# Start-up reordering: the Wq/Wk product over eight PSUM banks, the first transposes and bias terms moved later, x loads and expert-weight casts re-paced

A Trainium2 kernel in raw Bass for eight cores, reviewed for correctness before it was run.

## The reference

~~~python
import numpy as np
import jax
import jax.numpy as jnp
def _softmax(x, axis=-1):
    return jax.nn.softmax(x, axis=axis)
def _gelu(x):
    return jax.nn.gelu(x, approximate=True)
def _silu(x):
    return jax.nn.silu(x)
def _sigmoid(x):
    return jax.nn.sigmoid(x)
def _layernorm(x, axis=-1, eps=1e-5):
    m = jnp.mean(x, axis=axis, keepdims=True)
    v = jnp.var(x, axis=axis, keepdims=True)
    return (x - m) / jnp.sqrt(v + eps)
def _scatter_add(tgt, idx, src, axis=0):
    return tgt.at[idx].add(src)
def _segment_sum(src, seg, n):
    return jax.ops.segment_sum(src, seg, n)
kernel_name = 'mk_prb_d1_jaxref_1024_598236'
def setup_inputs(seed: int = 0):
    np.random.seed(seed)
    _w = jnp.asarray
    def _L0_attn_setup():
        import jax, jax.numpy as jnp
        import numpy as np
        D = 1024
        key = jax.random.key(seed)
        ks = jax.random.split(key, 7)
        s = D ** (-0.5)
        return {'x': jax.random.normal(ks[0], (8, 2048, D), dtype=jnp.float32), 'Wq': jax.random.normal(ks[1], (D, D), dtype=jnp.float32) * s, 'bq': jax.random.normal(ks[2], (D,), dtype=jnp.float32) * 0.01, 'Wk': jax.random.normal(ks[3], (D, D), dtype=jnp.float32) * s, 'bk': jax.random.normal(ks[4], (D,), dtype=jnp.float32) * 0.01, 'Wv': jax.random.normal(ks[5], (D, D), dtype=jnp.float32) * s, 'bv': jax.random.normal(ks[6], (D,), dtype=jnp.float32) * 0.01}
    _L0_attn_in = _L0_attn_setup()
    def _L0_ffn_setup():
        import jax, jax.numpy as jnp
        import numpy as np
        B, S, H, E = (2, 8192, 1024, 8)
        SCALE = 0.5
        key = jax.random.key(seed)
        k1, k2 = jax.random.split(key)
        x = jax.random.normal(k1, (B, S, H), dtype=jnp.float32)
        gate_w = jax.random.normal(k2, (E, H), dtype=jnp.float32) * 0.02
        coeff = SCALE * (1.0 + 0.05 * jnp.arange(E, dtype=jnp.float32))
        expert_w = coeff[:, None, None] * jnp.eye(H, dtype=jnp.float32)
        return {'x': x, 'gate_w': gate_w, 'expert_w': expert_w}
    _L0_ffn_in = _L0_ffn_setup()
    _d = {
        "L0_attn_x": _L0_attn_in["x"],
        "L0_attn_Wq": _L0_attn_in["Wq"],
        "L0_attn_bq": _L0_attn_in["bq"],
        "L0_attn_Wk": _L0_attn_in["Wk"],
        "L0_attn_bk": _L0_attn_in["bk"],
        "L0_attn_Wv": _L0_attn_in["Wv"],
        "L0_attn_bv": _L0_attn_in["bv"],
        "L0_ffn_gate_w": _L0_ffn_in["gate_w"],
        "L0_ffn_expert_w": _L0_ffn_in["expert_w"],
    }
    _x0 = _d["L0_attn_x"]
    _d["L0_attn_x"] = jax.random.normal(jax.random.fold_in(jax.random.key(seed), 1), (8, 4096, 1024), dtype=_x0.dtype)
    del _x0
    return _d
def reference(L0_attn_x, L0_attn_Wq, L0_attn_bq, L0_attn_Wk, L0_attn_bk, L0_attn_Wv, L0_attn_bv, L0_ffn_gate_w, L0_ffn_expert_w):
    def _L0_attn_ref(x, Wq, bq, Wk, bk, Wv, bv):
        import jax, jax.numpy as jnp
        import numpy as np
        D = 1024
        scale = x.shape[-1] ** (-0.5)
        Q = jnp.einsum('bsd,de->bse', x, Wq.T) + bq
        K = jnp.einsum('bsd,de->bse', x, Wk.T) + bk
        V = jnp.einsum('bsd,de->bse', x, Wv.T) + bv
        scores = jnp.einsum('bqd,bkd->bqk', Q, K) * scale
        attn = jax.nn.softmax(scores, axis=-1)
        return jnp.einsum('bqk,bkd->bqd', attn, V)
    def _L0_ffn_ref(x, gate_w, expert_w):
        import jax, jax.numpy as jnp
        import numpy as np
        B, S, H, E = (2, 8192, 1024, 8)
        SCALE = 0.5
        scores = jnp.einsum('bsh,eh->bse', x, gate_w)
        chosen = jnp.argmax(scores, axis=-1)
        onehot = jax.nn.one_hot(chosen, gate_w.shape[0], dtype=x.dtype)
        expert_out = jnp.einsum('bsh,efh->bsef', x, expert_w)
        return x + jnp.einsum('bsef,bse->bsf', expert_out, onehot)
    x = L0_attn_x
    xn = _layernorm(x, axis=-1)
    x = x + _L0_attn_ref(xn, L0_attn_Wq, L0_attn_bq, L0_attn_Wk, L0_attn_bk, L0_attn_Wv, L0_attn_bv) + _L0_ffn_ref(xn, L0_ffn_gate_w, L0_ffn_expert_w)
    return x
~~~

## The kernel before

This version passed the check below.

Parts that the change does not touch are left out, as marked.

~~~python
import contextlib
import numpy as np
import ml_dtypes
import concourse.bass as bass
import concourse.mybir as mybir
from concourse.bass_utils import run_bass_kernel_spmd
F32 = mybir.dt.float32
BF16 = mybir.dt.bfloat16
U32 = mybir.dt.uint32
Act = mybir.ActivationFunctionType
Alu = mybir.AluOpType
AX = mybir.AxisListType.X
D = 1024
NDC = 8
E = 8
C_ONE, C_ZERO, C_EPS = range(3)
CONST_VALS = [1.0, 0.0, 1e-5]
KB = 1024
NXR = 11
NRING = 20
NPR = 6
LAG = 20
def build_nc(S=4096):
    NT = S // 128
    NW = S // 512
    NQS = S // 256
    HP = NT // 2
    G = HP * NQS
    ND = G // 2
    NCT = NT + E - 1
    NGR = 3 * NCT
    EST = 160
    NPC = 4 * E
    nc = bass.Bass("TRN2", target_bir_lowering=False)
    x_h = nc.dram_tensor("x", [S, D], F32, kind="ExternalInput").ap()
    wq_h = nc.dram_tensor("wq", [D, D], F32, kind="ExternalInput").ap()
    wk_h = nc.dram_tensor("wk", [D, D], F32, kind="ExternalInput").ap()
    wvT_h = nc.dram_tensor("wvT", [D, D], F32, kind="ExternalInput").ap()
    ewl_h = nc.dram_tensor("ewl", [E * 2 * 128, 4096], F32, kind="ExternalInput").ap()
    gw_h = nc.dram_tensor("gw", [E, D], F32, kind="ExternalInput").ap()
    bqc_h = nc.dram_tensor("bqc", [128, 8], F32, kind="ExternalInput").ap()
    bkc_h = nc.dram_tensor("bkc", [128, 8], F32, kind="ExternalInput").ap()
    bv_h = nc.dram_tensor("bv", [1, D], F32, kind="ExternalInput").ap()
    cst_h = nc.dram_tensor("cst", [128, 8], F32, kind="ExternalInput").ap()
    i8_h = nc.dram_tensor("i8", [128, 8], F32, kind="ExternalInput").ap()
    idmb_h = nc.dram_tensor("idmb", [128, 128], BF16, kind="ExternalInput").ap()
    rc_h = nc.dram_tensor("rc", [128, 3 * NCT + 129], F32, kind="ExternalInput").ap()
    uo_h = nc.dram_tensor("uo", [128, 256], BF16, kind="ExternalInput").ap()
    out_h = nc.dram_tensor("out", [S + 256, D], F32, kind="ExternalOutput").ap()
    s_QT = nc.dram_tensor("s_QT", [NQS, 128, NDC * 256], BF16, kind="Internal").ap()
    s_V = nc.dram_tensor("s_V", [HP, 128, 2 * D], BF16, kind="Internal").ap()
    s_xnb = nc.dram_tensor("s_xnb", [S, D], BF16, kind="Internal").ap()
    s_w = nc.dram_tensor("s_w", [E * 2 * 128, 4096], BF16, kind="Internal").ap()
    gwrep = [bass.AP(gw_h.tensor, D * e, [[0, 128], [1, D]]) for e in range(E)]
    bvrep = bass.AP(bv_h.tensor, 0, [[0, 128], [1, D]])
    with contextlib.ExitStack() as _es:
        def sb(name, shape, dt):
            return _es.enter_context(nc.sbuf_tensor(name, shape, dt))
        def sem(name):
            return _es.enter_context(nc.semaphore(name))
        def at(name, shape, dt, kb):
            return nc.alloc_sbuf_tensor_at(name, shape, dt, offset=int(kb * KB) - 64)
        consts = sb("consts", [128, 8], F32)
# ... lines 64 to 83 left out
        KT = at("KT", [128, NDC * S], BF16, 20)
        gwb = at("gwb", [128, 4 * D], F32, 84)
        junk0 = at("junk0", [128, D], BF16, 100)
        junk1 = at("junk1", [128, D], BF16, 102)
        wv_b = at("wv_b", [128, NDC * D], BF16, 104)
        m_sb = at("m_sb", [128, NDC * D], BF16, 120)
        wq_b = at("wq_b", [128, NDC * D], BF16, 136)
        qt_sb = at("qt_sb", [128, 2 * 2 * NDC * 256], BF16, 136)
        wk_b = at("wk_b", [128, NDC * D], BF16, 152)
        xr = [at(f"xr{p}", [128, D], F32, kb) for p, kb in enumerate(
            [192, 196, 200, 168, 172, 220, 176, 180, 184, 188, 216])]
# ... lines 95 to 100 left out
        shift = at("shift", [128, 256], F32, 119)
        vr = [at(f"vr{k}", [128, 2 * D], BF16, 120 + 4 * k if k < 4 else 192 + 4 * k)
              for k in range(6)]
        o_sb = at("o_sb", [128, 2 * D], F32, 136)
# ... lines 105 to 125 left out
        qb = [qb0, qb1]
        junk = [junk0, junk1]
        ld_c = sem("ld_c")
        ld_x = [sem(f"ld_x{p}") for p in range(4)]
        ld_xp = [sem(f"ld_xp{p}") for p in range(NXR)]
        ld_wv = [sem(f"ld_wv{p}") for p in range(NDC)]
        ld_wqk = [sem(f"ld_wqk{p}") for p in range(NDC)]
        ld_bq = sem("ld_bq")
        ld_g = [sem(f"ld_g{p}") for p in range(4)]
        dv_br = sem("dv_br")
        dv_k = sem("dv_k")
        dv_c = sem("dv_c")
# ... lines 138 to 145 left out
        dv_s = sem("dv_s")
        dv_d = sem("dv_d")
        dv_g = sem("dv_g")
        dv_h = sem("dv_h")
# ... lines 150 to 156 left out
        ac_v = sem("ac_v")
        ac_m = sem("ac_m")
        ac_b = sem("ac_b")
        ac_q = sem("ac_q")
        ac_c = sem("ac_c")
# ... lines 162 to 166 left out
        pe_m = sem("pe_m")
        pe_b = sem("pe_b")
        pe_q = sem("pe_q")
        pe_s = sem("pe_s")
# ... lines 171 to 196 left out
        def cc(j):
            return consts[:, j:j + 1]
        with contextlib.ExitStack() as _ps:
            pA = _ps.enter_context(nc.psum_tensor("pA", [128, 1024], F32))
            pB = _ps.enter_context(nc.psum_tensor("pB", [128, 1024], F32))
            pS0 = _ps.enter_context(nc.psum_tensor("pS0", [128, 512], F32))
            pS1 = _ps.enter_context(nc.psum_tensor("pS1", [128, 512], F32))
            pM = _ps.enter_context(nc.psum_tensor("pM", [128, 512], F32))
            pL = _ps.enter_context(nc.psum_tensor("pL", [128, 512], F32))
            blk = _ps.enter_context(nc.Block("main"))
            pO = [pA, pB]
            pS = [pS0, pS1]
            pT = [pM[:].bitcast(BF16), pL[:].bitcast(BF16)]
            pMb = pM[:].bitcast(BF16)
            pLb = pL[:].bitcast(BF16)
            KT_v = KT[:].rearrange("p (c s) -> p c s", c=NDC)
            ring_v = ring[:].rearrange("p (r k q) -> p r k q", r=NRING // 2, k=4)
            def m_bank(j):
                b = j % 6
                return pS[b - 4][:] if b >= 4 else pO[b // 2][:, (b % 2) * 512:
                                                              (b % 2 + 1) * 512]
            def q_bank(w, dt):
                return pO[dt % 2][:, 0:512] if w == NW - 1 else pS[dt % 2][:]
            def kp(g):
                s, h = divmod(g, HP)
                return h if s % 2 == 0 else HP - 1 - h
            v_place, v_count, v_load = [], [], []
            n_loads = [0] * 6
            for gg in range(G):
                ss, hh = divmod(gg, HP)
                n_pl = 6 if ss < 8 or (ss == 8 and hh < 6) else 4
                v_place.append(kp(gg) % n_pl)
                v_load.append(ss == 0 or hh >= (6 if ss <= 8 else 4))
                n_loads[v_place[gg]] += v_load[gg]
                v_count.append(n_loads[v_place[gg]])
            def group_step(n):
                return EST + (n * 15) // 16
            def groups_at(st):
                return [n for n in range(NGR) if group_step(n) == st]
            def xr_t(i):
                return xr[i % NXR][:]
            dot_seq = ([(i, e) for e in range(4) for i in range(4)]
                       + [(i, e) for i in range(4, NT - 4) for e in range(4)]
                       + [(i, e) for e in range(4) for i in range(NT - 4, NT)])
            def xnb_t(i):
                return xnb[:, (i % 2) * D:(i % 2 + 1) * D]
            def ring_p(g):
                return ring[:, (g % NRING) * 512:(g % NRING + 1) * 512]
            def ring_d(d):
                r = d % (NRING // 2)
                return ring[:, r * 1024:(r + 1) * 1024]
            def pr_p(j):
                return pr[:, (j % NPR) * 512:(j % NPR + 1) * 512]
            @blk.sync
            def _(sy):
                sy.dma_start(consts[:], cst_h).then_inc(ld_c, 16)
                sy.dma_start(identb[:], idmb_h).then_inc(ld_c, 16)
                def x_load(i):
                    sy.dma_start(xr_t(i), x_h[i * 128:(i + 1) * 128, :]
                                 ).then_inc(ld_x[i], 16)
                def n_store(i):
                    sy.wait_ge(ac_n, i + 1)
                    sy.dma_start(s_xnb[i * 128:(i + 1) * 128, :], xnb_t(i)
                                 ).then_inc(st_n[i % 2], 16)
                def v_store(j):
                    sy.wait_ge(ac_v, 2 * j + 2)
                    sy.dma_start(s_V[j], vt[:, (j % 2) * 2 * D:(j % 2 + 1) * 2 * D]
                                 ).then_inc(st_v[j % 2], 16)
                def q_store(w):
                    sy.wait_ge(ac_q, 8 * w + 8)
                    sy.dma_start(s_QT[2 * w:2 * w + 2].rearrange("b p f -> p b f"),
                                 qt_sb[:, ((w + 1) % 2) * 4096:((w + 1) % 2 + 1) * 4096]
                                 .rearrange("p (b f) -> p b f", b=2)
                                 ).then_inc(st_q[w % 2], 16)
                x_load(0)
                x_load(1)
                sy.wait_ge(ld_wqk[4], 32)
                x_load(2)
                x_load(3)
                for i in range(4):
                    n_store(i)
                for i in range(NT):
                    if i + 4 < NT:
                        n_store(i + 4)
                    if i % 2 == 1:
                        v_store(i // 2)
                    if i % 4 == 3 and i >= 7:
                        q_store(i // 4 - 1)
                    if i == 28:
                        sy.wait_ge(dv_d, 22)
                        sy.wait_ge(ac_n, 22)
                        sy.wait_ge(st_q[0], 16)
                        sy.dma_start(qb[0][:], s_QT[0]).then_inc(ld_q[0], 16)
                for p in range(2):
                    sy.wait_ge(st_n[p], 16 * (NT // 2))
# ... lines 292 to 298 left out
                for jj in range(G):
# ... lines 300 to 303 left out
                    if v_load[jj]:
                        back = 6 if s < 8 else 4
                        if jj >= back:
                            sy.wait_ge(pe_p, jj - back + 1)
                        sy.dma_start(vr[v_place[jj]][:], s_V[kp(jj)]
                                     ).then_inc(ld_v[v_place[jj]], 16)
                    if jj == 3:
                        sy.wait_ge(dv_d, 28)
                        sy.wait_ge(ac_n, 28)
                        sy.dma_start(rc[:], rc_h).then_inc(ld_rc, 16)
# ... lines 314 to 317 left out
            def _(g):
                for dc in range(NDC):
                    g.dma_start(wq_b[:, dc * D:(dc + 1) * D],
                                wq_h[dc * 128:(dc + 1) * 128, :]).then_inc(ld_wqk[dc], 16)
                    g.dma_start(wk_b[:, dc * D:(dc + 1) * D],
                                wk_h[dc * 128:(dc + 1) * 128, :]).then_inc(ld_wqk[dc], 16)
                    if dc == 0:
                        g.dma_start(bqb[:], bqc_h).then_inc(ld_bq, 16)
                        g.dma_start(bkb[:], bkc_h).then_inc(ld_bq, 16)
                for dc in range(NDC):
                    g.dma_start(wv_b[:, dc * D:(dc + 1) * D],
                                wvT_h[dc * 128:(dc + 1) * 128, :]).then_inc(ld_wv[dc], 16)
                def x_load(i):
                    if i >= NXR:
                        g.wait_ge(dv_d, i - NXR + 1)
                        g.wait_ge(ac_n, i - NXR + 1)
                    g.dma_start(xr_t(i), x_h[i * 128:(i + 1) * 128, :]
                                ).then_inc(ld_xp[i % NXR], 16)
                def g_load(e):
                    if e >= 4:
                        g.wait_ge(dv_k, e - 3)
                    g.dma_start(gwb[:, (e % 4) * D:(e % 4 + 1) * D], gwrep[e]
                                ).then_inc(ld_g[e % 4], 16)
                x_load(4)
                g_load(0)
                x_load(5)
                g_load(1)
                x_load(6)
                g_load(2)
                x_load(7)
                g_load(3)
                for i in range(8, NXR):
                    x_load(i)
                def w_cast(k):
                    r, c = divmod(k, 2)
                    g.dma_start(s_w[r * 128:(r + 1) * 128, c * 2048:(c + 1) * 2048],
                                ewl_h[r * 128:(r + 1) * 128, c * 2048:(c + 1) * 2048]
                                ).then_inc(st_w, 16)
                for i in range(NXR, NT):
                    x_load(i)
                    if i >= 16:
                        w_cast(i - 16)
                def gx_load(i):
                    if i < 3:
                        g.wait_ge(dv_d, 23 + i)
                        g.wait_ge(ac_n, 23 + i)
                    elif i == 3:
                        g.wait_ge(st_q[0], 16 * (NW // 2))
                    else:
                        g.wait_ge(st_t[i % 4], 16 * (i // 4))
                    g.dma_start(gx[i % 4][:], x_h[i * 128:(i + 1) * 128, :]
                                ).then_inc(ld_gx[i % 4], 16)
                def t_store(i):
                    g.wait_ge(ac_x, i + 1)
                    g.dma_start(out_h[i * 128:(i + 1) * 128, :], gx[i % 4][:]
                                ).then_inc(st_t[i % 4], 16)
                def o_add(s, n_y):
                    for p in range(2):
                        if n_y > p:
                            g.wait_ge(st_y[p], 16 * ((n_y - p + 1) // 2))
# ... lines 378 to 390 left out
                        xg[ct % 2][:], None, s_xnb,
                        bass.IndirectOffsetOnAxis(perm_u[:, ct:ct + 1], 0),
                        bounds_check=last, oob_is_err=False).then_inc(ld_xg[ct % 2], 16)
                def w_gather(ct, h):
                    if ct >= 2:
                        g.wait_ge(pe_y, 2 * (ct - 2) + h + 1)
                    g.indirect_dma_start(
                        wx[ct % 2][h][:], None, s_w,
                        bass.IndirectOffsetOnAxis(wi[:, 2 * ct + h:2 * ct + h + 1], 0),
                        bounds_check=last, oob_is_err=False
                    ).then_inc(ld_w[ct % 2][h], 16)
                def y_scatter(ct, n_o):
                    if n_o > 0:
                        g.wait_ge(b_st, 32 * n_o)
                    g.wait_ge(ac_y, 2 * ct + 2)
                    g.indirect_dma_start(
                        out_h, bass.IndirectOffsetOnAxis(perm_u[:, ct:ct + 1], 0),
                        ys[ct % 2][:], None, compute_op=Alu.add).then_inc(st_y[ct % 2], 16)
                for i in range(3):
                    gx_load(i)
                for e in range(4, E):
                    g_load(e)
                n_o = 0
                for i in range(NT):
                    if 4 * i + 6 >= 16 * n_o + 43:
                        o_add(n_o, 0)
                        n_o += 1
                    t_store(i)
                    if i + 3 < NT:
                        gx_load(i + 3)
                    if i % 2 == 0:
                        w_cast(16 + i // 2)
                o_add(n_o, 0)
                n_o += 1
                g.wait_ge(dv_sl, 1)
                g.wait_ge(st_w, 16 * NPC)
                w_gather(0, 0)
                w_gather(0, 1)
                w_gather(1, 0)
                g.wait_ge(pe_p, 8 * HP + 6)
                w_gather(1, 1)
                o_add(n_o, 0)
                n_o += 1
                for p in range(4):
                    g.wait_ge(st_t[p], 16 * (NT // 4))
                g.wait_ge(dv_p, 1)
                x_gather(0)
                x_gather(1)
                for ct in range(NCT):
                    if n_o < NQS and group_step(3 * ct + 2) >= 16 * n_o + 43:
# ... lines 441 to 453 left out
            def _(v):
                def stat(i):
                    if i < 4:
                        v.wait_ge(ld_x[i], 16)
                    else:
                        v.wait_ge(ld_xp[i % NXR], 16 * (i // NXR + (i % NXR >= 4)))
                    b = bs[:, (i % 2) * 12:(i % 2 + 1) * 12]
# ... lines 461 to 469 left out
                def dot(k, i, e, src):
                    if k % 2 == 0:
                        v.drain()
                    return v.scalar_tensor_tensor(
                        junk[k % 2][:], src, mv[:, 2 * i:2 * i + 1],
                        gwb[:, (e % 4) * D:(e % 4 + 1) * D], op0=Alu.subtract,
                        op1=Alu.mult, accum_out=gd[:, i * E + e:i * E + e + 1])
                def dots(n0, n1):
                    for k in range(n0, n1):
# ... lines 479 to 482 left out
                        if e == 3:
                            o.then_inc(dv_d, 1)
                            if i == NT - 1:
                                v.drain()
                                v.memset(bs[:, 0:1], 0).then_inc(dv_k, 1)
                        elif i == NT - 1:
                            o.then_inc(dv_k, 1)
                v.wait_ge(ld_bq, 32)
                v.tensor_copy(junk0[:].rearrange("p (c k) -> p c k", c=NDC),
                              bqb[:].rearrange("p (c k) -> p c k", k=1)
                              .to_broadcast([128, NDC, 128])).then_inc(dv_br, 1)
                for j in range(3):
                    stat(2 * j)
                    stat(2 * j + 1)
                    negm(2 * j)
                    negm(2 * j + 1)
                v.wait_ge(pe_b, 1)
                for k in range(NT // 2):
                    if 2 * k + 6 < NT:
# ... lines 502 to 515 left out
                def laccum(d):
# ... lines 517 to 519 left out
                    if d % 8 == 0:
                        v.tensor_copy(lacc[:], p).then_inc(dv_a, 1)
                    else:
                        v.tensor_tensor(lacc[:], lacc[:], p, op=Alu.add).then_inc(dv_a, 1)
                    if d % 8 == 7:
# ... lines 525 to 668 left out
                def route_d():
# ... lines 670 to 676 left out
                    v.drain()
                    v.tensor_scalar(eo, eo, float(E - 1), None, op0=Alu.min)
                    v.drain()
                    v.memset(sm[:, 0:2], 0)
# ... lines 681 to 707 left out
                def route_e():
                    v.wait_ge(pe_pm, NT)
                    pt = pL[:, NCT:2 * NCT]
                    v.scalar_tensor_tensor(eo, pt, 0.0, padv, op0=Alu.is_equal, op1=Alu.mult)
                    v.tensor_copy(sm, pL[:, 0:NCT])
                    v.drain()
                    v.scalar_tensor_tensor(sm, pt, 128.0, sm, op0=Alu.mult, op1=Alu.add)
# ... lines 715 to 756 left out
            def _(s_):
                s_.wait_ge(ld_c, 32)
                def rs(j):
                    s_.wait_ge(dv_s, 2 * j + 2)
                    k = 2 * (j % 2)
                    s_.activation(lnv[:, k:k + 2],
                                  mv[:, 4 * j:4 * j + 4].rearrange("p (t k) -> p t k", k=2)
                                  [:, :, 1], Act.Ln, bias=cc(C_EPS))
                    s_.drain()
                    s_.activation(rstd[:, 2 * j:2 * j + 2], lnv[:, k:k + 2], Act.Exp,
                                  bias=cc(C_ZERO), scale=-0.5).then_inc(ac_r, 1)
                def xnorm(i):
                    s_.wait_ge(dv_nb, i + 1)
                    if i >= 2:
                        s_.wait_ge(pe_t, i - 1)
                        s_.wait_ge(st_n[i % 2], 16 * (i // 2))
                    s_.activation(xnb_t(i), xr_t(i), Act.Identity, bias=nb[:, i:i + 1],
                                  scale=rstd[:, i:i + 1]).then_inc(ac_n, 1)
                def te(i):
                    s_.wait_ge(pe_t, i + 1)
                    s_.activation(KT_v[:, :, i * 128:(i + 1) * 128],
                                  pT[i % 2].rearrange("p (c s) -> p c s", c=NDC),
                                  Act.Copy).then_inc(ac_t, 1)
                def ve(i):
                    j = i // 2
                    s_.wait_ge(pe_v, i + 1)
                    if i % 2 == 0 and j >= 2:
                        s_.wait_ge(st_v[j % 2], 16 * (j // 2))
                    o = (j % 2) * 2 * D + (i % 2) * D
                    s_.activation(vt[:, o:o + D], pO[i % 2][:], Act.Copy).then_inc(ac_v, 1)
                def me(j):
                    s_.wait_ge(pe_m, j + 1)
                    s_.activation(m_sb[:, j * 512:(j + 1) * 512], m_bank(j),
                                  Act.Copy).then_inc(ac_m, 1)
                def qe(w, dt):
                    s_.wait_ge(pe_q, 8 * w + dt + 1)
                    if dt == 0 and w >= 2:
                        s_.wait_ge(st_q[w % 2], 16 * (w // 2))
                    qv = qt_sb[:].rearrange("p (w b c q) -> p w b c q", w=2, b=2, c=NDC)
                    s_.activation(qv[:, (w + 1) % 2, :, dt, :],
                                  q_bank(w, dt).rearrange("p (b q) -> p b q", b=2),
                                  Act.Identity, bias=bp_sb[:, dt:dt + 1]).then_inc(ac_q, 1)
                rs(0)
                xnorm(0)
                xnorm(1)
                te(0)
                te(1)
                for j in range(6):
                    me(j)
                rs(1)
                xnorm(2)
                xnorm(3)
                for j in range(6, 9):
                    me(j)
                te(2)
                for j in range(9, 12):
                    me(j)
                te(3)
                for j in range(12, 16):
                    me(j)
                s_.wait_ge(pe_b, 1)
                s_.activation(bp_sb[:], pS[0][:, 0:8], Act.Copy)
                s_.activation(ub[:], pS[1][:, 0:8], Act.Copy)
                s_.activation(bb[:], pS[1][:, 8:9], Act.Copy).then_inc(ac_b, 1)
                s_.drain()
                rs(2)
                for i in range(NT):
                    if i + 4 < NT:
                        xnorm(i + 4)
                    if 4 <= i + 3 < NT:
                        te(i + 3)
                    ve(i)
                    if i >= 4:
                        qe(i // 4 - 1, 2 * (i % 4))
                        qe(i // 4 - 1, 2 * (i % 4) + 1)
                    if i % 2 == 0 and i + 6 < NT:
                        rs((i + 6) // 2)
                def xn_add(i):
                    s_.wait_ge(dv_g, i + 1)
                    s_.activation(gx[i % 4][:], gx[i % 4][:], Act.Identity,
                                  bias=nb[:, i:i + 1], scale=a1[:, i:i + 1]
                                  ).then_inc(ac_x, 1)
                def copy(gi):
                    s_.wait_ge(pe_s, gi + 1)
                    if gi == 8:
                        s_.wait_ge(dv_d, NT - 5)
                    if gi == 12:
                        s_.wait_ge(dv_d, NT)
                    if gi >= NRING:
                        s_.wait_ge(ac_e, gi - NRING + 1)
                    s_.activation(ring_p(gi), pS[gi % 2][:], Act.Copy).then_inc(ac_c, 1)
                    if gi < NDC:
                        qe(NW - 1, gi)
                def expo(j):
                    s_.wait_ge(dv_h, j // 2 + 1)
                    if j >= NPR:
                        s_.wait_ge(pe_p, j - NPR + 1)
                        s_.wait_ge(dv_a, (j - NPR) // 2 + 1)
                    s_.activation(pr_p(j), ring_p(j), Act.Exp, bias=cc(C_ZERO),
                                  scale=1.0 / 32.0).then_inc(ac_e, 1)
                def o_evict(s):
                    s_.wait_ge(pe_p, HP * (s + 1))
                    if s >= 1:
                        s_.wait_ge(b_st, 32 * s)
                    s_.activation(o_sb[:, 0:D], pA[:], Act.Copy).then_inc(ac_o, 1)
                    s_.activation(o_sb[:, D:2 * D], pB[:], Act.Copy).then_inc(ac_o, 1)
                def g_evict(n):
                    ct, k = divmod(n, 3)
                    if k == 0:
                        s_.wait_ge(pe_x, ct + 1)
                        s_.activation(xgT[:], pLb, Act.Copy).then_inc(ac_xg, 1)
                    else:
                        s_.wait_ge(pe_y, 2 * ct + k)
                        if k == 1 and ct >= 2:
                            s_.wait_ge(st_y[ct % 2], 16 * (ct // 2))
                        s_.activation(ys[ct % 2][:, (k - 1) * 512:k * 512], pL[:],
                                      Act.Copy).then_inc(ac_y, 1)
                s_.wait_ge(dv_ab, 1)
                for dd in range(ND + 24):
# ... lines 876 to 892 left out
            def _(t_):
                t_.wait_ge(ld_c, 32)
                def tp(i):
                    t_.wait_ge(ac_n, i + 1)
                    if i >= 2:
# ... lines 898 to 902 left out
                def vproj(i):
# ... lines 904 to 906 left out
                    for dc in range(NDC):
                        if i == 0:
                            t_.wait_ge(ld_wv[dc], 16)
                        for h in range(2):
                            mm = t_.matmul(pO[i % 2][:, h * 512:(h + 1) * 512],
                                           KT_v[:, dc, i * 128:(i + 1) * 128],
                                           wv_b[:, dc * D + h * 512:dc * D + (h + 1) * 512],
                                           start=(dc == 0), stop=(dc == NDC - 1))
                    mm.then_inc(pe_v, 1)
                def mprod(j, ec):
                    dc, h = divmod(j, 2)
                    return t_.matmul(m_bank(j),
                                     wq_b[:, ec * D + dc * 128:ec * D + (dc + 1) * 128],
                                     wk_b[:, ec * D + h * 512:ec * D + (h + 1) * 512],
                                     start=(ec == 0), stop=(ec == NDC - 1))
                def qproj(w, dt):
                    k = 8 * w + dt
                    if k >= 2:
                        t_.wait_ge(ac_q, k - 1)
                    for dc in range(NDC):
                        mm = t_.matmul(q_bank(w, dt),
                                       m_sb[:, dc * D + dt * 128:dc * D + (dt + 1) * 128],
                                       KT_v[:, dc, w * 512:(w + 1) * 512],
                                       start=(dc == 0), stop=(dc == NDC - 1))
                    mm.then_inc(pe_q, 1)
                tp(0)
                tp(1)
                for ec in range(NDC):
                    t_.wait_ge(ld_wqk[ec], 32)
                    for j in range(6):
                        mm = mprod(j, ec)
                        if ec == NDC - 1:
                            mm.then_inc(pe_m, 1)
                for j in range(6, 2 * NDC):
                    t_.wait_ge(ac_m, j - 5)
                    for ec in range(NDC):
                        mm = mprod(j, ec)
                    mm.then_inc(pe_m, 1)
                    if j == 8:
                        tp(2)
                    if j == 11:
                        tp(3)
                t_.wait_ge(ld_bq, 32)
                t_.wait_ge(dv_br, 1)
                t_.wait_ge(ac_m, 2 * NDC)
                for dt in range(NDC):
                    for ec in range(NDC):
                        t_.matmul(pS[0][:, dt:dt + 1],
                                  wk_b[:, ec * D + dt * 128:ec * D + (dt + 1) * 128],
                                  bqb[:, ec:ec + 1], start=(ec == 0), stop=(ec == NDC - 1))
                for dt in range(NDC):
                    for ec in range(NDC):
                        t_.matmul(pS[1][:, dt:dt + 1],
                                  wq_b[:, ec * D + dt * 128:ec * D + (dt + 1) * 128],
                                  bkb[:, ec:ec + 1], start=(ec == 0), stop=(ec == NDC - 1))
                for ec in range(NDC):
                    mm = t_.matmul(pS[1][:, 8:9], junk0[:, ec * 128:(ec + 1) * 128],
                                   bkb[:, ec:ec + 1], start=(ec == 0), stop=(ec == NDC - 1))
                mm.then_inc(pe_b, 1)
                for i in range(NT):
                    if 4 <= i + 3 < NT:
                        tp(i + 3)
                    vproj(i)
                    if i == 4:
                        t_.wait_ge(ac_b, 1)
                    if i >= 4:
                        qproj(i // 4 - 1, 2 * (i % 4))
                        qproj(i // 4 - 1, 2 * (i % 4) + 1)
                def cterm():
                    t_.wait_ge(ac_t, NT)
                    for i in range(NT):
                        for dc in range(NDC):
                            mm = t_.matmul(pL[:, i:i + 1], KT_v[:, dc, i * 128:(i + 1) * 128],
                                           ub[:, dc:dc + 1], start=(dc == 0),
                                           stop=(dc == NDC - 1))
                    mm.then_inc(pe_c, 1)
                def scores(gi):
                    s = gi // HP
                    if gi % HP == 0:
                        t_.wait_ge(ld_q[s % 2], 16 * (s // 2 + 1))
                    if gi >= 2:
                        t_.wait_ge(ac_c, gi - 1)
                    else:
                        t_.wait_ge(ac_q, 8 * NW - 8)
                        t_.wait_ge(ac_t, NT)
                    for kk in range(2):
                        k = 2 * kp(gi) + kk
                        for dc in range(NDC):
                            mm = t_.matmul(pS[gi % 2][:, kk * 256:(kk + 1) * 256],
                                           KT_v[:, dc, k * 128:(k + 1) * 128],
                                           qb[s % 2][:, dc * 256:(dc + 1) * 256],
                                           start=(dc == 0), stop=(dc == NDC - 1))
                    mm.then_inc(pe_s, 1)
                def pv(j):
                    if j == 0:
# ... lines 1002 to 1005 left out
                    for kk in range(2):
                        for q in range(2):
                            if j % HP == 0 and j > 0 and kk == 0:
                                t_.wait_ge(ac_o, 2 * (j // HP) - 1 + q)
                            for h in range(2):
                                o = kk * D + h * 512
                                mm = t_.matmul(
                                    pO[q][:, h * 512:(h + 1) * 512],
                                    p[:, kk * 256 + q * 128:kk * 256 + (q + 1) * 128],
                                    vr[v_place[j]][:, o:o + 512],
                                    start=(j % HP == 0 and kk == 0),
                                    stop=(j % HP == HP - 1 and kk == 1))
                    mm.then_inc(pe_p, 1)
                def lsum(s):
                    t_.wait_ge(dv_l, s + 1)
                    for q in range(2):
                        mm = t_.matmul(pM[:, 448 + q:449 + q], lfold[:, q * 128:(q + 1) * 128],
                                       cc(C_ONE), start=True, stop=True)
                    mm.then_inc(pe_l, 1)
                def rowmax_t(s):
                    t_.wait_ge(dv_f, s + 1)
# ... lines 1027 to 1036 left out
                def count():
                    t_.wait_ge(dv_oh, 1)
                    t_.wait_ge(dv_c, 1)
                    t_.matmul(pL[:, 0:256], uo[:, 0:128], oh[:], start=True, stop=True)
                    mm = t_.matmul(pL[:, 256:512], uo[:, 128:256], oh[:], start=True, stop=True)
                    mm.then_inc(pe_r, 1)
                def invert(t):
                    t_.wait_ge(dv_ra, t + 1)
                    k = t % 8
                    t_.matmul(pL[:, 0:2 * NCT], rsel[:, k * 128:(k + 1) * 128],
                              asel[:, 2 * NCT * k:2 * NCT * (k + 1)],
                              start=(t == 0), stop=(t == NT - 1)).then_inc(pe_pm, 1)
                def group(n):
                    ct, k = divmod(n, 3)
                    if k == 0:
                        t_.wait_ge(ld_xg[ct % 2], 16 * (ct // 2 + 1))
                        if ct >= 1:
                            t_.wait_ge(ac_y, 2 * ct)
                        else:
                            t_.wait_ge(dv_p, 1)
                        for dc in range(NDC):
# ... lines 1058 to 1060 left out
                        tr.then_inc(pe_x, 1)
                        return
                    h = k - 1
                    t_.wait_ge(ld_w[ct % 2][h], 16 * (ct // 2 + 1))
# ... lines 1065 to 1067 left out
                    for dc in range(NDC):
                        mm = t_.matmul(pL[:], xgT[:, dc * 128:(dc + 1) * 128],
                                       wx[ct % 2][h][:, dc * 512:(dc + 1) * 512],
                                       start=(dc == 0), stop=(dc == NDC - 1))
                    mm.then_inc(pe_y, 1)
                for gi in range(G + LAG + 4):
                    if gi < G:
# ... lines 1075 to 1094 left out
                    for n in groups_at(gi):
                        group(n)
    return nc
def _host_inputs(inputs, S=4096):
    f32 = np.float32
# ... lines 1100 to 1133 left out
_NC_CACHE = {}
def kernel(L0_attn_x, L0_attn_Wq, L0_attn_bq, L0_attn_Wk, L0_attn_bk,
           L0_attn_Wv, L0_attn_bv, L0_ffn_gate_w, L0_ffn_expert_w):
    S = 4096
# ... lines 1138 to 1155 left out
~~~

## The change

The change lets the tensor engine start on the Wq/Wk product as soon as each weight chunk lands, using all eight PSUM banks for the first eight output blocks and moving the x-tile transposes into the tail of that product. The first x loads are held until the weight chunks are mostly in, and the small bias matmuls move behind the first two V projections so that they no longer delay them. On the GpSimd queue the expert-weight casts leave the x-load loop and are paced by the gate-dot progress `dv_d`, so that they do not compete with the x tiles.

~~~diff
--- before.py
+++ after.py
@@ -211,11 +211,12 @@
             pLb = pL[:].bitcast(BF16)
             KT_v = KT[:].rearrange("p (c s) -> p c s", c=NDC)
             ring_v = ring[:].rearrange("p (r k q) -> p r k q", r=NRING // 2, k=4)
             def m_bank(j):
-                b = j % 6
-                return pS[b - 4][:] if b >= 4 else pO[b // 2][:, (b % 2) * 512:
-                                                              (b % 2 + 1) * 512]
+                b = j if j < 8 else (4, 5, 2, 3, 0, 1)[(j - 8) % 6]
+                if b >= 4:
+                    return (pS0, pS1, pM, pL)[b - 4][:]
+                return pO[b // 2][:, (b % 2) * 512:(b % 2 + 1) * 512]
             def q_bank(w, dt):
                 return pO[dt % 2][:, 0:512] if w == NW - 1 else pS[dt % 2][:]
             def kp(g):
                 s, h = divmod(g, HP)
@@ -267,11 +268,12 @@
                     sy.dma_start(s_QT[2 * w:2 * w + 2].rearrange("b p f -> p b f"),
                                  qt_sb[:, ((w + 1) % 2) * 4096:((w + 1) % 2 + 1) * 4096]
                                  .rearrange("p (b f) -> p b f", b=2)
                                  ).then_inc(st_q[w % 2], 16)
+                sy.wait_ge(ld_wqk[4], 32)
                 x_load(0)
                 x_load(1)
-                sy.wait_ge(ld_wqk[4], 32)
+                sy.wait_ge(ld_wqk[6], 32)
                 x_load(2)
                 x_load(3)
                 for i in range(4):
                     n_store(i)
@@ -354,10 +356,8 @@
                                 ewl_h[r * 128:(r + 1) * 128, c * 2048:(c + 1) * 2048]
                                 ).then_inc(st_w, 16)
                 for i in range(NXR, NT):
                     x_load(i)
-                    if i >= 16:
-                        w_cast(i - 16)
                 def gx_load(i):
                     if i < 3:
                         g.wait_ge(dv_d, 23 + i)
                         g.wait_ge(ac_n, 23 + i)
@@ -405,12 +405,15 @@
                     g.wait_ge(ac_y, 2 * ct + 2)
                     g.indirect_dma_start(
                         out_h, bass.IndirectOffsetOnAxis(perm_u[:, ct:ct + 1], 0),
                         ys[ct % 2][:], None, compute_op=Alu.add).then_inc(st_y[ct % 2], 16)
-                for i in range(3):
-                    gx_load(i)
-                for e in range(4, E):
-                    g_load(e)
+                for k in range(10):
+                    g.wait_ge(dv_d, min(NT - 10 + k, NT - 4))
+                    w_cast(k)
+                    if 2 <= k < 5:
+                        gx_load(k - 2)
+                    if k >= 6:
+                        g_load(k - 2)
                 n_o = 0
                 for i in range(NT):
                     if 4 * i + 6 >= 16 * n_o + 43:
                         o_add(n_o, 0)
@@ -418,9 +421,11 @@
                     t_store(i)
                     if i + 3 < NT:
                         gx_load(i + 3)
                     if i % 2 == 0:
-                        w_cast(16 + i // 2)
+                        w_cast(10 + i // 2)
+                for k in range(26, NPC):
+                    w_cast(k)
                 o_add(n_o, 0)
                 n_o += 1
                 g.wait_ge(dv_sl, 1)
                 g.wait_ge(st_w, 16 * NPC)
@@ -795,38 +800,37 @@
                     qv = qt_sb[:].rearrange("p (w b c q) -> p w b c q", w=2, b=2, c=NDC)
                     s_.activation(qv[:, (w + 1) % 2, :, dt, :],
                                   q_bank(w, dt).rearrange("p (b q) -> p b q", b=2),
                                   Act.Identity, bias=bp_sb[:, dt:dt + 1]).then_inc(ac_q, 1)
+                for j in range(8):
+                    me(j)
                 rs(0)
                 xnorm(0)
                 xnorm(1)
+                for j in range(8, 12):
+                    me(j)
                 te(0)
                 te(1)
-                for j in range(6):
-                    me(j)
                 rs(1)
                 xnorm(2)
                 xnorm(3)
-                for j in range(6, 9):
+                for j in range(12, 16):
                     me(j)
                 te(2)
-                for j in range(9, 12):
-                    me(j)
                 te(3)
-                for j in range(12, 16):
-                    me(j)
-                s_.wait_ge(pe_b, 1)
-                s_.activation(bp_sb[:], pS[0][:, 0:8], Act.Copy)
-                s_.activation(ub[:], pS[1][:, 0:8], Act.Copy)
-                s_.activation(bb[:], pS[1][:, 8:9], Act.Copy).then_inc(ac_b, 1)
-                s_.drain()
                 rs(2)
                 for i in range(NT):
                     if i + 4 < NT:
                         xnorm(i + 4)
                     if 4 <= i + 3 < NT:
                         te(i + 3)
                     ve(i)
+                    if i == 2:
+                        s_.wait_ge(pe_b, 1)
+                        s_.activation(bp_sb[:], pS[0][:, 0:8], Act.Copy)
+                        s_.activation(ub[:], pS[1][:, 0:8], Act.Copy)
+                        s_.activation(bb[:], pS[1][:, 8:9], Act.Copy).then_inc(ac_b, 1)
+                        s_.drain()
                     if i >= 4:
                         qe(i // 4 - 1, 2 * (i % 4))
                         qe(i // 4 - 1, 2 * (i % 4) + 1)
                     if i % 2 == 0 and i + 6 < NT:
@@ -928,46 +932,50 @@
                                        m_sb[:, dc * D + dt * 128:dc * D + (dt + 1) * 128],
                                        KT_v[:, dc, w * 512:(w + 1) * 512],
                                        start=(dc == 0), stop=(dc == NDC - 1))
                     mm.then_inc(pe_q, 1)
-                tp(0)
-                tp(1)
                 for ec in range(NDC):
                     t_.wait_ge(ld_wqk[ec], 32)
-                    for j in range(6):
+                    for j in range(8):
                         mm = mprod(j, ec)
                         if ec == NDC - 1:
                             mm.then_inc(pe_m, 1)
-                for j in range(6, 2 * NDC):
-                    t_.wait_ge(ac_m, j - 5)
+                for j in range(8, 2 * NDC):
+                    t_.wait_ge(ac_m, (5, 6, 3, 4, 1, 2, 9, 10)[j - 8])
                     for ec in range(NDC):
                         mm = mprod(j, ec)
                     mm.then_inc(pe_m, 1)
-                    if j == 8:
-                        tp(2)
-                    if j == 11:
-                        tp(3)
-                t_.wait_ge(ld_bq, 32)
-                t_.wait_ge(dv_br, 1)
-                t_.wait_ge(ac_m, 2 * NDC)
-                for dt in range(NDC):
+                    if j == 13:
+                        t_.wait_ge(ac_m, 8)
+                        tp(0)
+                        tp(1)
+                tp(2)
+                tp(3)
+                def bias_terms():
+                    t_.wait_ge(ld_bq, 32)
+                    t_.wait_ge(dv_br, 1)
+                    t_.wait_ge(ac_m, 2 * NDC)
+                    for dt in range(NDC):
+                        for ec in range(NDC):
+                            t_.matmul(pS[0][:, dt:dt + 1],
+                                      wk_b[:, ec * D + dt * 128:ec * D + (dt + 1) * 128],
+                                      bqb[:, ec:ec + 1], start=(ec == 0), stop=(ec == NDC - 1))
+                    for dt in range(NDC):
+                        for ec in range(NDC):
+                            t_.matmul(pS[1][:, dt:dt + 1],
+                                      wq_b[:, ec * D + dt * 128:ec * D + (dt + 1) * 128],
+                                      bkb[:, ec:ec + 1], start=(ec == 0), stop=(ec == NDC - 1))
                     for ec in range(NDC):
-                        t_.matmul(pS[0][:, dt:dt + 1],
-                                  wk_b[:, ec * D + dt * 128:ec * D + (dt + 1) * 128],
-                                  bqb[:, ec:ec + 1], start=(ec == 0), stop=(ec == NDC - 1))
-                for dt in range(NDC):
-                    for ec in range(NDC):
-                        t_.matmul(pS[1][:, dt:dt + 1],
-                                  wq_b[:, ec * D + dt * 128:ec * D + (dt + 1) * 128],
-                                  bkb[:, ec:ec + 1], start=(ec == 0), stop=(ec == NDC - 1))
-                for ec in range(NDC):
-                    mm = t_.matmul(pS[1][:, 8:9], junk0[:, ec * 128:(ec + 1) * 128],
-                                   bkb[:, ec:ec + 1], start=(ec == 0), stop=(ec == NDC - 1))
-                mm.then_inc(pe_b, 1)
+                        mm = t_.matmul(pS[1][:, 8:9], junk0[:, ec * 128:(ec + 1) * 128],
+                                       bkb[:, ec:ec + 1], start=(ec == 0), stop=(ec == NDC - 1))
+                    mm.then_inc(pe_b, 1)
+                t_.wait_ge(ac_m, 14)
                 for i in range(NT):
                     if 4 <= i + 3 < NT:
                         tp(i + 3)
                     vproj(i)
+                    if i == 1:
+                        bias_terms()
                     if i == 4:
                         t_.wait_ge(ac_b, 1)
                     if i >= 4:
                         qproj(i // 4 - 1, 2 * (i % 4))
~~~

## The check

The check is the build for the chip, then a run in the instruction-level simulator with its race detector on. The run must end, and the outputs must be finite and agree with the reference within bounds. The ways it can end:

A. it passes
B. a data race: two accesses to the same memory (SBUF, PSUM or DRAM) that nothing orders, a PSUM bank conflict among them
C. a semaphore race: a wait that different increments can meet, or an increment or clear that is not ordered with a wait and can change what the wait sees
D. deadlock or hang: instructions wait on each other for ever, whether the build finds the cycle, the simulator stops, or the run times out
E. NaN or inf turns up in an output or on the way
F. wrong values: finite, but they differ from the reference by more than the check allows
G. a read of memory that was never written or still holds another tile's data, or an access out of bounds
H. the build refuses the kernel: no space, an operand or instruction that the hardware rules do not allow, or a check of the builder such as low-precision accumulation
I. the chip stops the program with an error

## The review, before the run

**PSUM banks of the product.** `m_bank` gives j=0..7 the banks pA0, pA1, pB0, pB1, pS0, pS1, pM, pL. It gives j=8..15 the banks pS0, pS1, pB0, pB1, pA0, pA1, pS0, pS1.
- The earlier owners of those last eight are j=4, 5, 2, 3, 0, 1, 8, 9, so the required `ac_m` counts are 5, 6, 3, 4, 1, 2, 9, 10. That is exactly the tuple in the code.
- ACT evicts in order 0..15, so a count identifies its block.
- In the ec-outer loop each of the eight open groups has its own 2 KiB bank, so no `start` clears another group's bits.

**Hand-over of banks.**
- `tp(0)` and `tp(1)` write pM and pL, last owned by j=6 and 7. `t_.wait_ge(ac_m, 8)` covers both.
- `vproj(0)` writes pA (j=12, 13), covered by `t_.wait_ge(ac_m, 14)`. `vproj(1)` writes pB (j=10, 11), covered too.
- `bias_terms` writes pS0 and pS1 (j=14, 15) after `ac_m` 16.
- ACT reads these banks at i=2 after `pe_b`. The next writer is `qproj(0, 0)` at PE i=4, after `ac_b`.

**Deadlock around the first products.** ACT runs me(0..7), rs(0), xnorm(0,1), me(8..11), te(0,1), rs(1), xnorm(2,3), me(12..15), te(2,3), rs(2).
- PE j=8..13 need at most `ac_m` 6. `tp(0)` and `tp(1)` need `ac_n` 1 and 2, which ACT reaches without any product past j=7.
- me(8..11) need `pe_m` 12, already issued before `tp(0)`.
- j=14 and j=15 need `ac_m` 9 and 10, both before te(0).
- xnorm(2) needs `pe_t` 1 and `st_n[0]` 16, neither of which depends on me(12).

**Least trusted place: the later `pe_b`.** DVE still stops at `v.wait_ge(pe_b, 1)` before the k loop that produces stat(6) and stat(7). ACT at i=0 ends in rs(3), which waits `dv_s` 8, so ACT is stuck until PE finishes `bias_terms` at i=1.
- Before that point PE needs tp(4), hence `ac_n` 5. xnorm(4) stands at the head of ACT i=0, ahead of rs(3).
- xnorm(4) needs `dv_nb` 5. negm(4) is in DVE's three-trip prologue, before the `pe_b` wait. It needs rs(2), which ACT runs before its loop.
- xnorm(4) also needs `pe_t` 3 (tp(2)) and `st_n[0]` 32 (stores of tiles 0 and 2). Both are available.
- `vproj(1)` needs te(1), and `bias_terms` needs `ac_m` 16. Both precede the ACT loop.
- The chain closes, `pe_b` fires and rs(3) proceeds. ACT i=2 then needs tp(5) and vproj(2), which do not need `ac_b`. PE asks for `ac_b` only at i=4.

**Operands kept alive longer.**
- `junk0` carries the broadcast bq until `pe_b`, and the dots that overwrite it still sit behind that wait.
- `qt_sb` lies on `wq_b` at 136 KB. Its first write is qe(0,0) after `pe_q` 1, which PE issues after `bias_terms`.
- `bp_sb` is written at ACT i=2 and drained before its first use at i=4.
- `m_sb` is complete, because PE passed `ac_m` 16 before the first qproj.
- `lnv` slot 0 in rs(2) follows rs(1)'s drain.

**Sync queue.** `ld_wqk[4]` and `ld_wqk[6]` each get two increments of 16, and the wait is for 32. GpSimd issues those loads with no waits, so the delayed x loads cannot block.

**GpSimd queue.**
- Cast indices are 0..9 in the paced loop, 10..25 at even i, and 26..31 after. That is 32 = `NPC`, each once, matching `st_w` 16*32.
- gx_load(0..2) runs at k=2..4 and g_load(4..7) at k=6..9, with their own guards kept.
- The pacing waits reach at most `dv_d` 28. The x loads and gate rows 0..3 that tiles 0..27 need are all issued earlier.
- `dv_k` 1..3 comes from dots on tile 31 and 4 from the memset behind its last dot; the tile's load is also already issued.

**Numerics.** Each product block still accumulates over the same eight ec chunks in the same order and lands in the same `m_sb` columns. The casts write the same bytes. No value changes.

The hidden lines of `tp` and `vproj` are assumed to hold the usual `ac_t` and `ac_v` guards. The diff does not touch them.

Chances: A 92%, B 2%, C 1%, D 3%, E 0.3%, F 1%, G 0.4%, H 0.2%, I 0.1%.

Forecast: A.

## The result

The version passed the check. It also gave the right result on a Trainium2 chip.

## Which parts matter

Each of these was run through the same check:

- the change without its part at lines 940 to 970 (from `for j in range(6, 2 * NDC):`) of the kernel before: failed with a data race ("PsumBankConflict: PSUM bank conflict (core 0): Activation READ(pM) and the earlier PE WRITE(pM) both use PSUM bank 6, partitions 0-31, and nothing orders them: the earlier instruction is PE instruction #72 and engine Activation is only synchronized with PE instructions through #63. Two engines may not access one 2048-byte PSUM bank within the same 32-partition quadrant at the same time, reads included and whether or not their bytes overlap (here partitions 0-127 on PE and 0-127 on Activation): the bank is one single-ported RAM per partition and the hardw")

## Why

**Eight banks, sixteen blocks.** `b = j if j < 8 else (4, 5, 2, 3, 0, 1)[(j - 8) % 6]` gives blocks 8 to 15 the banks pS0, pS1, pB0, pB1, pA0, pA1, pS0, pS1. Their earlier owners are blocks 4, 5, 2, 3, 0, 1, 8 and 9. ACT evicts in order, so `ac_m` must reach 5, 6, 3, 4, 1, 2, 9 and 10, which is the tuple in `t_.wait_ge(ac_m, (5, 6, 3, 4, 1, 2, 9, 10)[j - 8])`.

Keeping the old `j - 5` with the new banks would ask for 3 at block 8, where 5 is needed. PE could then write pS0 before `me(4)` has read it. Block 9 would have the same fault, with 4 asked for and 6 needed. That single slip was not run.

**What the partial run shows.** Without the part at lines 940 to 970, the loop starts again at j=6 and waits for `ac_m` 1, while the new `m_bank(6)` is pM. The report names pM, PE #72, and Activation synchronized only through PE #63.

Numbering matmuls from one and not counting waits, the ec loop holds 64. Block 6's last is #63, and the repeated block 6 covers #65 to #72. The report then reads as `me(6)` released by `pe_m` 7 while PE rewrites pM. The numbering convention is inferred from this fit.

That version repeats two blocks and also loses `tp(0)` and `tp(1)`. It shows that the old loop, with its start and waits, does not fit the new bank map and the eight-block ec loop. It does not test each wait.

**Hand-over to transposes and V projection.** `tp(0)` and `tp(1)` use pM and pL, last held by blocks 6 and 7; `t_.wait_ge(ac_m, 8)` covers both. `vproj(0)` uses pA, last held by blocks 12 and 13; `t_.wait_ge(ac_m, 14)` covers it, and also blocks 10 and 11 in pB. Removing either wait was not run.

**Where the bias terms stand.** DVE stops at `v.wait_ge(pe_b, 1)` after three prologue trips, that is after `stat(0)` to `stat(5)`. ACT's loop trip 0 ends in `rs(3)`, which waits for `dv_s` 8. ACT therefore stays in trip 0 until PE raises `pe_b`.

PE raises it in trip 1, after `tp(4)` and `vproj(1)`. `tp(4)` needs `ac_n` 5 from `xnorm(4)`, which ACT runs in trip 0 before `rs(3)`. The chain closes.

One trip later it would not. In PE code order `tp(5)` would then precede `bias_terms()`, and `tp(5)` needs `ac_n` 6 from `xnorm(5)`. In ACT code order `xnorm(5)` follows `rs(3)`, which waits for DVE, which waits for `pe_b`. With `if i == 2:` on PE the three engines would wait in a ring. This was not run, and it assumes that `stat(6)` lies in the left-out lines after the `pe_b` wait.

**Banks and operands of the bias terms.** The terms land in pS0 and pS1 after `t_.wait_ge(ac_m, 2 * NDC)`. The first `qproj` writes pS0 at i=4 and has no `ac_q` wait for k below 2, and `t_.wait_ge(ac_b, 1)` orders it after ACT's reads. The wait of `tp(7)` for `ac_n` 8, earlier in the same trip, points the same way, since `xnorm(7)` follows those reads in ACT's queue. `junk0` is reused by the dots only behind `pe_b`. `qt_sb` over `wq_b` is first written after `pe_q` 1, which comes after `bias_terms()`.

**Casts.** The indices are 0 to 9, 10 to 25 and 26 to 31, so 32 in all. This meets `g.wait_ge(st_w, 16 * NPC)`. Without the last loop, GpSimd would wait there for ever (not run).

**Not settled.** What else lies over `wk_b` at 152 KB is in left-out lines; the clean race detector run covers it. No run shows whether the change is faster.

## On a chip

The version also gave the right result on a Trainium2 chip, so values on hardware are not left open for that run. An unordered PSUM bank hand-over would matter there: the Trainium skill's "PSUM — Partial Sum Buffer" says that colliding accesses are not stalled and can return wrong data. The race detector reported none in this version. Speed on the chip is not shown.

## The review in hindsight

The forecast was right. The deciding steps were pairing each block with the earlier owner of its bank, "so the required `ac_m` counts are 5, 6, 3, 4, 1, 2, 9, 10", and following the later `pe_b` through PE, DVE and ACT until "The chain closes". The partial run bears on the first: with the old loop against the new banks, the detector found a conflict on pM.

Two things were left unsaid. The review follows the `pe_b` chain but does not say how little slack it has. `tp(5)` stands first in the next PE trip, so, if `stat(6)` lies behind the `pe_b` wait, the same place one trip later would deadlock; the same trace would have shown this.

Under operands kept alive longer, it treats `wq_b` and `qt_sb` but never mentions `wk_b`, which `bias_terms` also reads after `vproj(0)`. The shown allocations put nothing else at 152 KB, and the lines that might are left out. The review's closing note on assumed lines names only `tp` and `vproj`, so this assumption went unstated.

## What to carry to other kernels

When a change alters which PSUM bank a block uses, list for each block the earlier owner of that bank and recompute the eviction count it must wait for. The map, the loop bounds and the waits form one unit: here the new map with the old loop gave a bank conflict between ACT and PE. The Trainium skill's "PSUM — Partial Sum Buffer" gives the rule to guard by: bank and quadrant, not address. When a producer moves later in its queue, follow every engine that waits for it, directly or through another engine, to the wait where it stops, and check that nothing placed before the producer needs work behind those waits.
